# A change to a kernel

A Trainium2 kernel in raw Bass. Each change is traced through the code before it is run; then its result is given, and at the end why.

## The inputs

From the reference program:

~~~python
kernel_name = 'mk_flamingo_gated_d1_seqx_r8_0825c8'
~~~

The reference program's inputs, by name, type and shape:

~~~text
x: float32 [16, 64, 256]
ctx_1024: float32 [16, 64, 128]
g_xattn: float32 [1]
g_ffn: float32 [1]
L0_xattn_Wq: float32 [256, 2048]
L0_xattn_Wk: float32 [128, 2048]
L0_xattn_Wv: float32 [128, 2048]
L0_xattn_Wo: float32 [2048, 256]
L0_xattn_gq: float32 [128]
L0_xattn_gk: float32 [128]
L0_ffn_ln1_w: float32 [256]
L0_ffn_ln2_w: float32 [256]
L0_ffn_wq: float32 [256, 2048]
L0_ffn_wk: float32 [256, 2048]
L0_ffn_wv: float32 [256, 2048]
L0_ffn_wo: float32 [2048, 256]
L0_ffn_gate_w: float32 [16, 256]
L0_ffn_eg_w: float32 [16, 176, 256]
L0_ffn_eu_w: float32 [16, 176, 256]
L0_ffn_ed_w: float32 [16, 256, 176]
L0_ffn_sg_w: float32 [352, 256]
L0_ffn_su_w: float32 [352, 256]
L0_ffn_sd_w: float32 [256, 352]
~~~

## The kernel

This version passes the check below. Parts that the changes do not touch are left out, as marked.

~~~python
from contextlib import ExitStack
import concourse.bass as bass
from concourse import mybir
F32 = mybir.dt.float32
F32R = mybir.dt.float32r
ALU = mybir.AluOpType
ACT = mybir.ActivationFunctionType
AX = mybir.AxisListType.X
P = 128
LN_EXP = "natural_log_exp_and_others"
SEQ = 64
HALVES = 2
class Counter:
    def __init__(self, sem):
        self.sem, self.n = sem, 0
    def mark(self, instruction):
        instruction.then_inc(self.sem, 1)
        self.n += 1
    def link(self, engine, instruction):
        self.mark(instruction)
        engine.wait_ge(self.sem, self.n)
class Unit:
    def __init__(self, plan, kind, half, offset, j=0):
        self.plan, self.kind, self.half, self.offset, self.j = plan, kind, half, offset, j
        self.count = plan.counts[kind]
        self.i = j * 2 + offset
        before = half * self.count + offset
        self.parity = before % 2
# ... lines 29 to 32 left out
        self.last = self.static and self.i == self.count - 1
        self.very_first = self.first and half == 0
        self.deferred = kind == "a" and not (self.last and half == HALVES - 1)
        self.in_first_pair = self.static and self.i < 2 and half == 0
        self.stage_number = plan.stages.index((kind, half))
        self.needs_tokens, self.tokens_number = self.first, self.stage_number + 1
    def next(self):
        if not self.last:
            return Unit(self.plan, self.kind, self.half, self.offset + 1, self.j)
        if self.stage_number + 1 < len(self.plan.stages):
            return Unit(self.plan, *self.plan.stages[self.stage_number + 1], 0)
        return None
    def prev(self):
        if not self.first:
            return Unit(self.plan, self.kind, self.half, self.offset - 1, self.j)
        if self.stage_number:
            kind, half = self.plan.stages[self.stage_number - 1]
            return Unit(self.plan, kind, half, self.plan.counts[kind] - 1)
        return None
    def done(self, back=0):
        return self.j * 2 + (self.half * self.count + self.offset + 1 - back)
    def pair_number(self):
        return self.j + (self.half * (self.count // 2) + self.offset // 2 + 1)
    def loads(self):
        return self.pair * 16 + 16
class Plan:
    def __init__(self, stages, counts, straight, pieces):
        self.stages, self.counts, self.straight, self.pieces = stages, counts, straight, pieces
    def piece(self, u):
        return self.pieces.get((u.kind, u.half, u.i), (None, None)) if u.static else (None, None)
    def run(self, engine, kind, half, body):
        beside = [i for k, h, i in self.pieces if (k, h) == (kind, half)]
        looped = (min(beside + [self.straight[kind]]) - 1) // 2
        body(Unit(self, kind, half, 0))
        with engine.Fori(0, looped) as j:
            body(Unit(self, kind, half, 1, j))
            body(Unit(self, kind, half, 2, j))
        for i in range(1 + 2 * looped, self.counts[kind]):
            body(Unit(self, kind, half, i))
def plan_of(heads, chunks, shared_chunks):
    pieces = {}
    def beside(kind, half, start, names, step):
        for n, name in enumerate(names.split()):
            pieces[kind, half, start + n] = (name, step)
# ... lines 77 to 83 left out
    beside("m", 1, chunks - shared_chunks - 1, "blend", ("t", 1))
    stages = [(kind, half) for kind in "abm" for half in range(HALVES)]
    return Plan(stages, {"a": heads, "b": heads, "m": chunks},
                {"a": heads - 2, "b": heads - 2, "m": chunks - shared_chunks - 1}, pieces)
def flamingo_layer(nc, x, ctx_t, ctx, head_a, head_b, pair_v, chunk_m, small, out, shared_units):
    TOK, D = x.shape
    H = head_a.shape[0]
    C = ctx.shape[1]
    CH = chunk_m.shape[0]
    E = 16
    SETUP = 8
    TOP = 6
    WARM_UP = 20
    HT = TOK // HALVES
    NT = HT // P
    KD = D // P
    SPB = P // SEQ
    NS = HT // SEQ
    SCALE = float(P) ** -0.5
    UNITS = 2 * P // E
    GROUPS = 2
    SHARED = -(-shared_units // P)
    assert C == P and D == 2 * P and HT == 512
    AQ, AK, AV, AO = 0, D, 0, C
    A1, A2 = D + P, C + D
    B1, B2 = 2 * D, D
    PAIR = 2 * P
    MG, MU = 0, D
    M1, M2 = 2 * D, D
    SM_GQ, SM_GK, SM_LN1, SM_LN2, SM_GX, SM_GF, SM_GATE = 0, 1, 2, 4, 6, 7, 8
    SM_ID = SM_GATE + KD * E
    SM_MASK = SM_ID + P
    SM_TIE = SM_MASK + SEQ
    SM_W = SM_TIE + E * E
    with ExitStack() as stack:
        def sb(name, shape, dt=F32):
            return stack.enter_context(nc.sbuf_tensor(name, shape, dt))
        def psum(name):
            return stack.enter_context(nc.psum_tensor(name, [P, 512], F32))
        def sem(name):
            return stack.enter_context(nc.semaphore(name))
        sm = sb("sm", [P, SM_W])
        ident = sm[:, SM_ID:SM_ID + P]
        xs = sb("xs", [P, HALVES, NT, D])
        ys = sb("ys", [P, HALVES, NT, D])
        ctx_sb = sb("ctx_sb", [P, HALVES * NT, C])
        ctxt = sb("ctxt", [P, TOK])
        ctxt_hi, ctxt_lo = sb("ctxt_hi", [P, TOK], F32R), sb("ctxt_lo", [P, TOK], F32R)
        xt = sb("xt", [P, KD, HT])
        xt_hi = [sb(f"xt_hi{h}", [P, KD, HT], F32R) for h in range(HALVES)]
        xt_lo = [sb(f"xt_lo{h}", [P, KD, HT], F32R) for h in range(HALVES)]
        hn = sb("hn", [P, NT, D])
        ones, ones_of = sb("ones", [P, 1]), sb("ones_of", [P, SPB, P], F32R)
# ... lines 137 to 146 left out
        def halves_of(name, shape):
            return [[sb(f"{name}_{part}{p}", shape, F32R) for p in range(2)] for part in ("hi", "lo")]
        wq_hi, wq_lo = halves_of("wq", [P, D])
        wk_hi, wk_lo = halves_of("wk", [P, D])
        wo_hi, wo_lo = halves_of("wo", [P, D])
        raw_v = sb("raw_v", [P, KD * PAIR])
# ... lines 153 to 167 left out
        pv_hi, pv_lo = halves_of("pv", [P, HT])
        gs, gu, hh = sb("gs", [P, HT]), sb("gu", [P, HT]), sb("hh", [P, HT])
        unit_w = [sb(f"unit_w{h}", [P, GROUPS, HT]) for h in range(HALVES)]
        bn = sb("bn", [P, NT, 6])
        mv = sb("mv", [P, NT, 2])
# ... lines 173 to 182 left out
        ld_small, ld_ctx = sem("ld_small"), sem("ld_ctx")
        ld_ctxt = [sem(f"ld_ctxt{h}") for h in range(HALVES)]
        ld_x = [[sem(f"ld_x{h}_{t}") for t in range(NT)] for h in range(HALVES)]
        ld_a1 = [sem(f"ld_a1_{p}") for p in range(2)]
        ld_a2 = [sem(f"ld_a2_{p}") for p in range(2)]
# ... lines 188 to 193 left out
        def stage_sems(tag, names):
            return {n: sem(f"{tag}_{n}") for n in names.split()}
        A = stage_sems("a", "wq_hi wq_lo wk_hi wk_lo q_done k_done sq_q sq_k sq_k_hi sq_k_lo qt kt scores scaled max "
                       "sub exp sum inv norm_lo norm_hi t_done attn_t vo_done vo_hi vo_lo ssk_done ssq_done ln_q "
                       "ln_k ln_qk r_qk pv_done pv_hi pv_lo wo_done")
        B = stage_sems("b", "wq_hi wq_lo wk_hi wk_lo wv_hi wv_lo wo_hi wo_lo q_done k_done v_done qt kt vs scores scaled max sub exp sum inv norm_lo norm_hi t_done attn_t "
                       "pv_done pv_hi pv_lo wo_done")
        M = stage_sems("m", "wg_hi wg_lo wu_hi wu_lo wd_hi wd_lo g_done u_done silu weighted hh hh_hi hh_lo down")
        dve, act = Counter(sem("dve_step")), Counter(sem("act_step"))
# ... lines 203 to 217 left out
        def tiles(ap):
            return ap.rearrange("p (t n) -> p t n", t=NT)
        stages = {"a": A, "b": B, "m": M}
        plan = plan_of(H, CH, SHARED)
        STAGES = plan.stages
        PREP = {(step, half): n for n, (step, half) in enumerate((s_, h_) for s_ in "xyt" for h_ in range(HALVES))}
        piece_at, run_units = plan.piece, plan.run
        def first_unit(kind, half):
            return Unit(plan, kind, half, 0)
        def turn_banks(u):
            return (bank_p, {"a": bank_v, "b": bank_s, "m": bank_t}[u.kind])
        def gate_bank(u):
            return (bank_q, bank_v)[u.parity]
        def up_bank(u):
            return (bank_k, bank_s)[u.parity]
        block = stack.enter_context(nc.Block())
        @block.sync
        def _(sp):
            x_v = x.rearrange("(h t p) d -> h p t d", h=HALVES, p=P)
            out_v = out.rearrange("(h t p) d -> h p t d", h=HALVES, p=P)
            def load_a1(u):
                sp.dma_start(raw_a1[u.parity][:], head_a[bass.ds(u.i, 1), :, 0:A1].rearrange("h p n -> p (h n)")).then_inc(ld_a1[u.parity], 16)
            def load_a2(u):
                sp.dma_start(raw_a2[u.parity][:], head_a[bass.ds(u.i, 1), :, A1:A1 + A2].rearrange("h p n -> p (h n)")).then_inc(ld_a2[u.parity], 16)
            def load_b1(u):
                sp.dma_start(raw_b1[u.parity][:], head_b[bass.ds(u.i, 1), :, 0:B1].rearrange("h p n -> p (h n)")).then_inc(ld_b1[u.parity], 16)
            def load_b2(u):
                sp.dma_start(raw_b2[u.parity][:], head_b[bass.ds(u.i, 1), :, B1:B1 + B2].rearrange("h p n -> p (h n)")).then_inc(ld_b2[u.parity], 16)
            def load_v(first):
                pair = first.j + first.offset // 2
                sp.dma_start(raw_v[:], pair_v[bass.ds(pair, 1)].rearrange("h p n -> p (h n)")).then_inc(ld_v, 16)
            def load_m1(u):
                sp.dma_start(raw_m1[u.parity][:], chunk_m[bass.ds(u.i, 1), :, 0:M1].rearrange("h p n -> p (h n)")).then_inc(ld_m1[u.parity], 16)
            def load_m2(u):
                sp.dma_start(raw_m2[u.parity][:], chunk_m[bass.ds(u.i, 1), :, M1:M1 + M2].rearrange("h p n -> p (h n)")).then_inc(ld_m2[u.parity], 16)
            def load_x(half):
                for t in range(NT):
                    sp.dma_start(xs[:, half, t], x_v[half, :, t]).then_inc(ld_x[half][t], 16)
# ... lines 256 to 266 left out
            for i in range(2):
                load_b1(Unit(plan, "b", 0, i))
                load_b2(Unit(plan, "b", 0, i))
                load_m1(Unit(plan, "m", 0, i))
                load_m2(Unit(plan, "m", 0, i))
            def refill(kind, half, loads):
                def unit(u):
                    if kind == "b" and not u.odd:
                        sp.wait_ge(B["wv_lo"], u.pair_number() - 1)
                        load_v(u)
                    for load, users in loads:
                        for user in users:
                            sp.wait_ge(user, u.done(2))
                        load(u)
                count = plan.counts[kind]
                start = 0 if half else 2
                pairs = (count - start) // 2
                with sp.Fori(0, pairs) as j:
                    unit(Unit(plan, kind, half, start, j))
                    unit(Unit(plan, kind, half, start + 1, j))
                if (count - start) % 2:
                    unit(Unit(plan, kind, half, count - 1))
            refill("a", 0, [(load_a1, (A["wq_lo"], A["wk_lo"])), (load_a2, (A["vo_done"],))])
            refill("a", 1, [(load_a1, (A["wq_lo"], A["wk_lo"]))])
            for half in range(HALVES):
                refill("b", half, [(load_b1, (B["wq_lo"], B["wk_lo"])), (load_b2, (B["wo_lo"],))])
            for half in range(HALVES):
                refill("m", half, [(load_m1, (M["wg_lo"], M["wu_lo"])), (load_m2, (M["wd_lo"],))])
            for half in range(HALVES):
                for b in range(2):
                    sp.wait_ge(out_ready, 2 * half + b + 1)
                    sp.dma_start(out_v[half, :, 2 * b:2 * b + 2], xs[:, half, 2 * b:2 * b + 2]).then_inc(st_out, 16)
            sp.wait_ge(st_out, 16 * 2 * HALVES)
        @block.tensor
        def _(pe):
            def project(bank, w_hi, w_lo, m_hi, m_lo, chunks=KD):
                n = 0
                for k in range(chunks):
                    cols = slice(k * P, (k + 1) * P)
                    for w, m in ((w_hi, m_hi), (w_hi, m_lo), (w_lo, m_hi)):
                        last = nc.tensor.matmul(bank[:], w[:, cols], m(k), start=n == 0, stop=n == 3 * chunks - 1)
                        n += 1
                return last
            def tokens_hi(u):
                return lambda k: xt_hi[u.half][:, k, :]
            def tokens_lo(u):
                return lambda k: xt_lo[u.half][:, k, :]
            def clear_acc(u):
                if u.stage_number:
                    if u.kind == "m" and u.half:
                        pe.wait_ge(out_ready, 2)
                    else:
                        pe.wait_ge(acc_free, 2 * u.stage_number)
                for bank in acc:
                    last = nc.tensor.matmul(bank[:], zeros[:, 0:P], zeros[:], start=True, stop=True, skip_group_check=True)
            def output(u):
                if u.kind == "a":
                    pe.wait_ge(A["pv_lo"], u.done())
                    if u.half == 0:
                        pe.wait_ge(A["vo_lo"], u.done())
                    w_hi, w_lo = vo_hi[:, bass.ds(u.i, 1), :].squeeze(1), vo_lo[:, bass.ds(u.i, 1), :].squeeze(1)
                    done = A["wo_done"]
                elif u.kind == "b":
                    pe.wait_ge(B["pv_lo"], u.done())
                    pe.wait_ge(B["wo_lo"], u.done())
                    w_hi, w_lo = wo_hi[u.parity][:], wo_lo[u.parity][:]
                    done = B["wo_done"]
                else:
                    pe.wait_ge(M["hh_lo"], u.done())
                    pe.wait_ge(M["wd_lo"], u.done())
                    w_hi, w_lo = wo_hi[u.parity][:], wo_lo[u.parity][:]
                    done = M["down"]
                hi, lo = pv_hi[u.parity], pv_lo[u.parity]
                for t in range(NT):
                    tok = slice(t * P, (t + 1) * P)
                    for w, m in ((hi, w_hi), (hi, w_lo), (lo, w_hi)):
                        last = nc.tensor.matmul(acc[t // 2][:, (t % 2) * D:(t % 2 + 1) * D], w[:, tok], m,
                                                start=False, stop=True, skip_group_check=True)
                    if u.kind == "m" and u.last and t == 1:
                        last.then_inc(down_part, 1)
                last.then_inc(done, 1)
            def project_first(u):
                if u.needs_tokens:
                    pe.wait_ge(xt_lo_ready, u.tokens_number)
                if u.kind == "a":
                    pe.wait_ge(A["wq_lo"], u.done())
                    project(bank_q, wq_hi[u.parity], wq_lo[u.parity], tokens_hi(u), tokens_lo(u)).then_inc(A["q_done"], 1)
                elif u.kind == "b":
                    pe.wait_ge(B["wq_lo"], u.done())
                    project(bank_q, wq_hi[u.parity], wq_lo[u.parity], tokens_hi(u), tokens_lo(u)).then_inc(B["q_done"], 1)
                else:
                    if not u.in_first_pair:
                        pe.wait_ge(M["silu"], u.done(2))
                    pe.wait_ge(M["wg_lo"], u.done())
                    project(gate_bank(u), wq_hi[u.parity], wq_lo[u.parity], tokens_hi(u), tokens_lo(u)).then_inc(M["g_done"], 1)
                    if not u.in_first_pair:
                        pe.wait_ge(M["hh"], u.done(2))
                    pe.wait_ge(M["wu_lo"], u.done())
                    project(up_bank(u), wk_hi[u.parity], wk_lo[u.parity], tokens_hi(u), tokens_lo(u)).then_inc(M["u_done"], 1)
            def project_keys(u):
                if u.kind == "a":
                    pe.wait_ge(A["wk_lo"], u.done())
                    if u.needs_tokens:
                        pe.wait_ge(ctxt_lo_ready, u.half + 1)
                    toks = slice(u.half * HT, (u.half + 1) * HT)
                    project(bank_k, wk_hi[u.parity], wk_lo[u.parity], lambda k: ctxt_hi[:, toks], lambda k: ctxt_lo[:, toks], 1)\
                        .then_inc(A["k_done"], 1)
                elif u.kind == "b":
                    pe.wait_ge(B["wk_lo"], u.done())
                    project(bank_k, wk_hi[u.parity], wk_lo[u.parity], tokens_hi(u), tokens_lo(u)).then_inc(B["k_done"], 1)
            def project_values(first, second_tiles):
                number = first.pair_number()
                pe.wait_ge(B["wv_lo"], number)
                if second_tiles:
                    pe.wait_ge(B["vs"], number * 2 - 1)
                for b in range(NT // 2):
                    t = b + second_tiles * (NT // 2)
                    n = 0
                    for k in range(KD):
                        x_hi, x_lo = (x[first.half][:, k, t * P:(t + 1) * P] for x in (xt_hi, xt_lo))
                        cols = slice(k * PAIR, (k + 1) * PAIR)
                        for m, w in ((x_hi, wv_hi), (x_hi, wv_lo), (x_lo, wv_hi)):
                            last = nc.tensor.matmul(bank_v[:, b * PAIR:(b + 1) * PAIR], m, w[:, cols],
                                                    start=n == 0, stop=n == 3 * KD - 1)
                            n += 1
                last.then_inc(B["v_done"], 1)
            def value_out(u):
                pe.wait_ge(ld_a2[u.parity], u.loads())
                nc.tensor.matmul(bank_v[:, 0:D], raw_a2[u.parity][:, AV:AV + C], raw_a2[u.parity][:, AO:AO + D],
                                 start=True, stop=True).then_inc(A["vo_done"], 1)
            def norm_q(u):
                pe.wait_ge(A["sq_q"], u.done())
                for t in range(NT):
                    last = nc.tensor.matmul(bank_v[:, D + t:D + t + 1], sq_q[:, t * P:(t + 1) * P], ones[:],
                                            start=True, stop=True)
                last.then_inc(A["ssq_done"], 1)
            def norm_k(u):
                pe.wait_ge(A["sq_k_lo"], u.done())
                if not u.very_first:
                    pe.wait_ge(A["scaled"], u.done(1))
                for s in range(SPB):
                    for part, square in enumerate((sq_k_hi, sq_k_lo)):
                        keys = square[:].rearrange("p (t s k) -> p t s k", s=SPB, k=SEQ)[:, :, s, :]
                        first, final = s + part == 0, s + part == SPB
                        last = nc.tensor.matmul(bank_s[:, NT * SEQ:2 * NT * SEQ], ones_of[:, s, :], keys,
                                                start=first, stop=final)
                last.then_inc(A["ssk_done"], 1)
            def scores(u):
                stage = stages[u.kind]
                pe.wait_ge(stage["qt"], u.done())
                pe.wait_ge(stage["kt"], u.done())
                if u.kind == "a":
                    pe.wait_ge(A["ln_k"], u.done())
                for b in range(NS):
                    tok = slice(b * SEQ, (b + 1) * SEQ)
                    t, s = b // SPB, b % SPB
                    last = nc.tensor.matmul(bank_s[s * SEQ:(s + 1) * SEQ, t * SEQ:(t + 1) * SEQ], qt[:, tok], kt[:, tok],
                                            start=True, stop=True)
                last.then_inc(stage["scores"], 1)
            def turn_attn(u):
                stage = stages[u.kind]
                pe.wait_ge(stage["norm_hi"], u.done())
                for t in range(NT):
                    last = nc.tensor.transpose(bank_t[:, t * P:(t + 1) * P], attn[:, t, :], ident)
                last.then_inc(stage["t_done"], 1)
            def attn_values(u):
                stage = stages[u.kind]
                if u.kind == "a" and u.very_first:
                    pe.wait_ge(ld_ctx, 16)
                pe.wait_ge(stage["attn_t"], u.done())
                if u.kind == "b" and not u.odd:
                    pe.wait_ge(B["vs"], u.pair_number() * 2)
                for t in range(NT):
                    value = ctx_sb[:, u.half * NT + t, :] if u.kind == "a" else vs[:, t, u.odd * P:(u.odd + 1) * P]
                    last = nc.tensor.matmul(bank_p[:, t * P:(t + 1) * P], value, attn_t[:, t * P:(t + 1) * P],
                                            start=True, stop=True)
                last.then_inc(stage["pv_done"], 1)
            def turn_tokens(step, banks):
                pe.wait_ge(tok_ready, PREP[step] + 1)
                for k, bank in enumerate(banks):
                    for t in range(NT):
                        last = nc.tensor.transpose(bank[:, t * P:(t + 1) * P], hn[:, t, k * P:(k + 1) * P], ident)
                last.then_inc(pe_tr, 1)
            def prepare(u):
                piece, step = piece_at(u)
                if piece in ("turn", "spread") and u.kind == "b":
                    pe.wait_ge(B["scaled"], u.done())
                if piece == "turn":
                    turn_tokens(step, turn_banks(u))
                    return [(xt_lo_ready, PREP[step] + 1)]
                if piece == "logits":
                    pe.wait_ge(xt_ready, step[1] + 1)
                    pe.wait_ge(xt_lo_ready, PREP[step] + 1)
                    for t in range(NT):
                        for k in range(KD):
                            last = nc.tensor.matmul(bank_p[:, t * E:(t + 1) * E], xt[:, k, t * P:(t + 1) * P],
                                                    sm[:, SM_GATE + k * E:SM_GATE + (k + 1) * E],
                                                    start=k == 0, stop=k == KD - 1)
                    last.then_inc(pe_gate, 1)
                    return [(logits_sub, step[1] + 1)]
                if piece == "spread":
                    pe.wait_ge(cw_ready, step[1] + 1)
                    for g, bank in enumerate(turn_banks(u)):
                        experts = slice(g * E // GROUPS, (g + 1) * E // GROUPS)
                        for t in range(NT):
                            last = nc.tensor.transpose(bank[:, t * P:(t + 1) * P],
                                                       cw[:, t, experts, :].rearrange("p e n -> p (e n)"), ident)
                    last.then_inc(pe_cw, 1)
                    return [(unit_w_ready, step[1] + 1)]
                return []
            def head(u):
                prev, nxt = u.prev(), u.next()
                scores(u)
                if prev and prev.deferred:
                    attn_values(prev)
                if nxt.kind == "a":
                    project_keys(nxt)
                project_first(nxt)
                second_tiles = u.kind == "b" and not u.odd
                if second_tiles:
                    project_values(u, True)
                if u.kind == "a":
                    pe.wait_ge(A["ln_q"], u.done())
                if prev:
                    pe.wait_ge(stages[prev.kind]["pv_lo"], prev.done())
                held = prepare(u)
                if prev:
                    output(prev)
                if nxt.kind == "b" and not second_tiles:
                    project_keys(nxt)
                values_of_a = u.kind == "a" and u.half == 0
                if values_of_a and not held:
                    value_out(u)
                if nxt.kind == "a":
                    norm_k(nxt)
                turn_attn(u)
                if nxt.kind == "b" and second_tiles:
                    project_keys(nxt)
                for semaphore, value in held:
                    pe.wait_ge(semaphore, value)
                if values_of_a and held:
                    value_out(u)
                if nxt.kind == "a":
                    norm_q(nxt)
                if nxt.kind == "b" and not second_tiles:
                    project_values(nxt, False)
                if not u.deferred:
                    attn_values(u)
                if u.first:
                    clear_acc(u)
            def chunk(u):
                prev, nxt = u.prev(), u.next()
                if u.very_first:
                    output(prev)
                if nxt:
                    project_first(nxt)
                prepare(u)
                if u.first:
                    clear_acc(u)
                output(u)
            pe.wait_ge(setup_pool, SETUP)
            for _ in range(WARM_UP):
                nc.tensor.matmul(bank_s[:], zeros[:, 0:P], zeros[:], start=True, stop=True)
            pe.wait_ge(ld_small, 16)
            start = first_unit("a", 0)
            project_keys(start)
            turn_tokens(("x", 0), (bank_p, bank_t))
            for _ in range(WARM_UP // 2):
                nc.tensor.matmul(bank_s[:], zeros[:, 0:P], zeros[:], start=True, stop=True)
            project_first(start)
            norm_q(start)
            norm_k(start)
            for kind, half in STAGES:
                run_units(pe, kind, half, chunk if kind == "m" else head)
        @block.scalar
        def _(act_e):
            def rough_root(step):
                act_e.wait_ge(var_ready, PREP[step] + 1)
                act.link(act_e, nc.scalar.activation(st[:, 1, :], st[:, 0, :], ACT.Ln))
                nc.scalar.activation(st[:, 1, :], st[:, 1, :], ACT.Exp, scale=-0.5).then_inc(rough, 1)
            def mean_squares(source):
                for t in range(NT):
                    act.link(act_e, nc.scalar.activation(junk[:], source[:, t, :], ACT.Square, scale=float(D) ** -0.5,
                                                         accum_out=ms[:, t:t + 1]))
            def root_of_squares():
                act.link(act_e, nc.scalar.activation(st[:, 1, :], ms[:], ACT.Ln, bias=eps6[:, 0:1]))
                nc.scalar.activation(st[:, 1, :], st[:, 1, :], ACT.Exp, scale=-0.5).then_inc(rough, 1)
            def take_tokens(step, banks):
                kind, half = step
                act_e.wait_ge(pe_tr, PREP[step] + 1)
                if kind == "t" and half:
                    act_e.wait_ge(pe_gate, half)
                for k, bank in enumerate(banks):
                    def take(target):
                        if kind == "x":
                            return nc.scalar.activation(target[:, k, :], bank[:], ACT.Copy)
                        col = (SM_LN1 if kind == "y" else SM_LN2) + k
                        return nc.scalar.activation(target[:, k, :], bank[:], ACT.Identity, scale=sm[:, col:col + 1])
                    if kind == "t":
                        last = take(xt)
                    take(xt_hi[half]).then_inc(xt_hi_ready, 1)
                if kind == "t":
                    last.then_inc(xt_ready, 1)
            def prepare(u):
                piece, step = piece_at(u)
                if piece == "norm":
                    rough_root(step)
                if piece == "root":
                    if u.kind == "m":
                        act_e.preload_act_table_set(LN_EXP)
                    root_of_squares()
                if piece == "sums":
                    if step[0] == "y":
                        act_e.wait_ge(y_ready, step[1] + 1)
                    else:
                        act_e.wait_ge(acc_free, STAGES.index(("b", step[1])) * 2 + 2)
                    mean_squares(ys[:, step[1]])
                if piece == "turn":
                    take_tokens(step, turn_banks(u))
                if piece == "logits":
                    act_e.wait_ge(logits_sub, step[1] + 1)
                    nc.scalar.activation(rt[:, 1], rt[:, 0], ACT.Exp).then_inc(logits_exp, 1)
                if piece == "spread":
                    act_e.wait_ge(pe_cw, step[1] + 1)
                    for g, bank in enumerate(turn_banks(u)):
                        last = nc.scalar.activation(unit_w[step[1]][:, g, :], bank[:], ACT.Copy)
                    last.then_inc(unit_w_ready, 1)
            def square_q(u):
                act_e.wait_ge(A["q_done"], u.done())
                nc.scalar.activation(sq_q[:], bank_q[:], ACT.Square, scale=SCALE).then_inc(A["sq_q"], 1)
            def square_k(u):
                act_e.wait_ge(A["k_done"], u.done())
                nc.scalar.activation(sq_k[:], bank_k[:], ACT.Square, scale=SCALE).then_inc(A["sq_k"], 1)
                nc.scalar.activation(sq_k_hi[:], bank_k[:], ACT.Square, scale=SCALE).then_inc(A["sq_k_hi"], 1)
            def take_k(u):
                if u.kind == "a":
                    nc.scalar.activation(kt[:], bank_k[:], ACT.Identity, scale=gqk[:, 0:1]).then_inc(A["kt"], 1)
                if u.kind == "b":
                    act_e.wait_ge(B["k_done"], u.done())
                    nc.scalar.activation(kt[:], bank_k[:], ACT.Copy).then_inc(B["kt"], 1)
            def take_v(first, second_tiles):
                act_e.wait_ge(B["v_done"], first.pair_number() * 2 - (not second_tiles))
                at = second_tiles * (NT // 2)
                nc.scalar.activation(vs[:, at:at + NT // 2, :], bank_v[:].rearrange("p (t n) -> p t n", n=PAIR),
                                     ACT.Copy).then_inc(B["vs"], 1)
            def log_q(u):
                act_e.wait_ge(A["ssq_done"], u.done())
                nc.scalar.activation(ln_q[:], bank_v[:, D:D + NT], ACT.Ln, bias=eps5[:, 0:1]).then_inc(A["ln_q"], 1)
            def log_k(u):
                act_e.wait_ge(A["ssk_done"], u.done())
                nc.scalar.activation(ln_k[:], tiles(bank_s[:, NT * SEQ:2 * NT * SEQ]), ACT.Ln, bias=eps5[:, 0:1])\
                    .then_inc(A["ln_k"], 1)
            def roots(u):
                act_e.wait_ge(A["ln_qk"], u.done())
                nc.scalar.activation(r_qk[:], ln_qk[:], ACT.Exp, scale=-0.5).then_inc(A["r_qk"], 1)
            def take_values(u):
                stage = stages[u.kind]
                act_e.wait_ge(stage["pv_done"], u.done())
                nc.scalar.activation(pv_hi[u.parity][:], bank_p[:], ACT.Copy).then_inc(stage["pv_hi"], 1)
            def gate(u):
                act_e.wait_ge(M["g_done"], u.done())
                if not u.very_first:
                    act_e.wait_ge(M["weighted"], u.done(1))
                nc.scalar.activation(gs[:], gate_bank(u)[:], ACT.Silu).then_inc(M["silu"], 1)
            def split_hidden(u):
                act_e.wait_ge(M["hh"], u.done())
                if not u.in_first_pair:
                    act_e.wait_ge(M["down"], u.done(2))
                nc.scalar.activation(pv_hi[u.parity][:], hh[:], ACT.Copy).then_inc(M["hh_hi"], 1)
            def head(u):
                stage, nxt = stages[u.kind], u.next()
                if u.prev() and u.prev().deferred:
                    take_values(u.prev())
                if nxt.kind == "a":
                    square_k(nxt)
                act_e.wait_ge(stage["sub"], u.done())
                nc.scalar.activation(ex[:], sc_sub[:], ACT.Exp).then_inc(stage["exp"], 1)
                if nxt.kind == "a":
                    square_q(nxt)
                if nxt.kind == "m":
                    gate(nxt)
                if nxt.kind == "m" or nxt.next().kind == "m":
                    split_up(nxt.next(), u)
                second_tiles = u.kind == "b" and not u.odd
                if second_tiles:
                    take_v(u, True)
                prepare(u)
                if not second_tiles:
                    take_k(nxt)
                if nxt.kind == "a":
                    log_k(nxt)
                act_e.wait_ge(stage["t_done"], u.done())
                nc.scalar.activation(attn_t[:], bank_t[:], ACT.Copy).then_inc(stage["attn_t"], 1)
                if second_tiles:
                    take_k(nxt)
                if nxt.kind == "a":
                    log_q(nxt)
                if u.kind == "a" and u.half == 0:
                    act_e.wait_ge(A["vo_done"], u.done())
                    nc.scalar.activation(vo_hi[:, bass.ds(u.i, 1), :].squeeze(1), bank_v[:, 0:D], ACT.Copy)\
                        .then_inc(A["vo_hi"], 1)
                if not u.deferred:
                    take_values(u)
                if nxt.kind == "b" and not second_tiles:
                    take_v(nxt, False)
                if nxt.kind == "a":
                    roots(nxt)
            def split_down(u):
                if not u.in_first_pair:
                    act_e.wait_ge(M["down"], u.done(2))
                act_e.wait_ge(ld_m2[u.parity], u.loads())
                nc.scalar.activation(wo_hi[u.parity][:], raw_m2[u.parity][:], ACT.Copy).then_inc(M["wd_hi"], 1)
            def split_up(u, user):
                act_e.wait_ge(M["u_done"] if user.kind == "m" else B["k_done"], user.done())
                act_e.wait_ge(ld_m1[u.parity], u.loads())
                nc.scalar.activation(wk_hi[u.parity][:], raw_m1[u.parity][:, MU:MU + D], ACT.Copy).then_inc(M["wu_hi"], 1)
            def chunk(u):
                nxt = u.next()
                after = nxt.next() if nxt else None
                if u.very_first:
                    split_hidden(u)
                    split_down(u)
                if nxt:
                    gate(nxt)
                    split_down(nxt)
                if after:
                    split_up(after, u)
                if nxt:
                    split_hidden(nxt)
                prepare(u)
            def split_context(half):
                act_e.wait_ge(ld_ctxt[half], 16)
                toks = slice(half * HT, (half + 1) * HT)
                nc.scalar.activation(ctxt_hi[:, toks], ctxt[:, toks], ACT.Copy).then_inc(ctxt_hi_ready, 1)
            act_e.wait_ge(ld_small, 16)
            nc.scalar.activation(tg[:], sm[:, SM_GX:SM_GF + 1], ACT.Tanh).then_inc(setup_act, 1)
            act_e.preload_act_table_set(LN_EXP)
            split_context(0)
            act_e.wait_ge(setup_dve, 1)
            act_e.wait_ge(setup_pool, SETUP)
            rough_root(("x", 0))
            start = first_unit("a", 0)
            square_k(start)
            take_k(start)
            take_tokens(("x", 0), (bank_p, bank_t))
            square_q(start)
            log_q(start)
            log_k(start)
            roots(start)
            split_context(1)
            for kind, half in STAGES:
                run_units(act_e, kind, half, chunk if kind == "m" else head)
        @block.vector
        def _(v):
            def link(ins):
                dve.link(v, ins)
            roots_taken = Counter(rough)
            def await_root():
                roots_taken.n += 1
                v.wait_ge(rough, roots_taken.n)
            def refined_root():
                link(nc.vector.tensor_tensor(st[:, 3, :], st[:, 0, :], st[:, 1, :], ALU.mult))
                link(nc.vector.tensor_tensor(st[:, 4, :], st[:, 3, :], st[:, 1, :], ALU.mult))
                link(nc.vector.tensor_scalar(st[:, 5, :], st[:, 4, :], -0.5, 1.5, ALU.mult, ALU.add))
                link(nc.vector.tensor_tensor(st[:, 2, :], st[:, 1, :], st[:, 5, :], ALU.mult))
            def per_expert(ap):
                return ap.unsqueeze(2).to_broadcast([P, NT, E])
            mine = rt[:, 2].unsqueeze(3).to_broadcast([P, NT, E, E])
            others = rt[:, 2].unsqueeze(2).to_broadcast([P, NT, E, E])
            def prepare_piece(piece, step, u=None):
                if not piece:
                    return
                kind, half = step
# ... lines 740 to 809 left out
            def split_pv(u):
                stage = stages[u.kind]
                v.wait_ge(stage["pv_hi"], u.done())
                nc.vector.tensor_tensor(pv_lo[u.parity][:], bank_p[:], pv_hi[u.parity][:], ALU.subtract).then_inc(stage["pv_lo"], 1)
            def softmax(u):
# ... lines 815 to 825 left out
                nc.vector.tensor_reduce(sc_max[:], sc[:], AX, ALU.max).then_inc(stage["max"], 1)
                if u.prev() and u.prev().deferred:
                    split_pv(u.prev())
                v.wait_ge(stage["max"], u.done())
                nc.vector.tensor_tensor(sc_sub[:], sc[:], sc_max[:].unsqueeze(2).to_broadcast([P, NT, SEQ]),
# ... lines 831 to 841 left out
            def take_q(u):
                if u.kind == "a":
                    v.wait_ge(A["sq_q"], u.done())
                    nc.vector.tensor_copy(qt[:], bank_q[:]).then_inc(A["qt"], 1)
                if u.kind == "b":
                    v.wait_ge(B["q_done"], u.done())
                    nc.vector.tensor_copy(qt[:], bank_q[:]).then_inc(B["qt"], 1)
            def split_first(u, user):
                if user:
                    v.wait_ge(M["g_done"] if user.kind == "m" else stages[user.kind]["q_done"], user.done())
                if u.kind == "a":
                    v.wait_ge(ld_a1[u.parity], u.loads())
                    nc.vector.tensor_copy(wq_hi[u.parity][:], raw_a1[u.parity][:, AQ:AQ + D]).then_inc(A["wq_hi"], 1)
                elif u.kind == "b":
                    v.wait_ge(ld_b1[u.parity], u.loads())
                    nc.vector.tensor_copy(wq_hi[u.parity][:], raw_b1[u.parity][:, 0:D]).then_inc(B["wq_hi"], 1)
                else:
                    v.wait_ge(ld_m1[u.parity], u.loads())
                    nc.vector.tensor_copy(wq_hi[u.parity][:], raw_m1[u.parity][:, MG:MG + D]).then_inc(M["wg_hi"], 1)
            def split_second(u, user):
                if user:
                    v.wait_ge(M["u_done"] if user.kind == "m" else stages[user.kind]["k_done"], user.done())
                if u.kind == "a":
                    nc.vector.tensor_copy(wk_hi[u.parity][:, 0:P], raw_a1[u.parity][:, AK:AK + P]).then_inc(A["wk_hi"], 1)
                elif u.kind == "b":
                    nc.vector.tensor_copy(wk_hi[u.parity][:], raw_b1[u.parity][:, D:2 * D]).then_inc(B["wk_hi"], 1)
            def split_values(first):
                number = first.pair_number()
                if not first.very_first:
                    v.wait_ge(B["v_done"], (number - 1) * 2)
                v.wait_ge(ld_v, number * 16)
                nc.vector.tensor_copy(wv_hi[:], raw_v[:]).then_inc(B["wv_hi"], 1)
            def split_out(u):
                if not u.in_first_pair:
                    v.wait_ge(B["wo_done"], u.done(2))
                v.wait_ge(ld_b2[u.parity], u.loads())
                nc.vector.tensor_copy(wo_hi[u.parity][:], raw_b2[u.parity][:]).then_inc(B["wo_hi"], 1)
            def weigh_gate(u):
                if u.needs_tokens:
                    v.wait_ge(unit_w_ready, u.half + 1)
                if u.static and u.i >= CH - SHARED:
                    weights = ones[:].to_broadcast([P, HT])
                else:
                    weights = unit_w[u.half][:, u.offset % GROUPS, :]
                v.wait_ge(M["silu"], u.done())
                nc.vector.tensor_tensor(gu[:], gs[:], weights, ALU.mult).then_inc(M["weighted"], 1)
            def multiply_up(u):
                v.wait_ge(M["weighted"], u.done())
                v.wait_ge(M["u_done"], u.done())
                if not u.very_first:
                    v.wait_ge(M["hh_hi"], u.done(1))
                nc.vector.tensor_tensor(hh[:], up_bank(u)[:], gu[:], ALU.mult).then_inc(M["hh"], 1)
            def split_hidden(u):
                v.wait_ge(M["hh_hi"], u.done())
                nc.vector.tensor_tensor(pv_lo[u.parity][:], hh[:], pv_hi[u.parity][:], ALU.subtract).then_inc(M["hh_lo"], 1)
            def read_acc(last):
                kind, half = last.kind, last.half
                if kind != "m":
                    v.wait_ge(stages[kind]["wo_done"], last.done())
                for b in range(2):
                    two = slice(2 * b, 2 * b + 2)
                    part = acc[b][:].rearrange("p (t d) -> p t d", d=D)
                    if kind == "m" and b == 0:
                        v.wait_ge(down_part, half + 1)
                    if kind == "m" and b == 1:
                        v.wait_ge(M["down"], last.done())
                    if kind == "b":
                        add = nc.vector.tensor_tensor(ys[:, half, two], part, ys[:, half, two], ALU.add)
                    else:
                        gate = tg[:, 0:1] if kind == "a" else tg[:, 1:2]
                        add = nc.vector.scalar_tensor_tensor(xs[:, half, two], part, gate, xs[:, half, two],
                                                             ALU.mult, ALU.add)
                    add.then_inc(out_ready if kind == "m" else acc_free, 1)
                if kind != "m":
                    v.wait_ge(acc_free, STAGES.index((kind, half)) * 2 + 2)
            def head(u):
                prev, nxt = u.prev(), u.next()
                after = nxt.next()
                softmax(u)
                turning = piece_at(u)[0] == "turn"
                if turning:
                    prepare_piece(*piece_at(u), u)
                take_q(nxt)
                split_first(after, u)
                if after.kind != "m":
                    split_second(after, u)
                if nxt.kind == "m":
                    weigh_gate(nxt)
                    multiply_up(nxt)
                if u.first and prev:
                    read_acc(prev)
                if not turning:
                    prepare_piece(*piece_at(u), u)
                if u.kind == "b":
                    split_out(u)
                if u.kind == "a" and u.half == 0:
                    v.wait_ge(A["vo_hi"], u.done())
                    this = bass.ds(u.i, 1)
                    nc.vector.tensor_tensor(vo_lo[:, this, :].squeeze(1), bank_v[:, 0:D], vo_hi[:, this, :].squeeze(1),
                                            ALU.subtract).then_inc(A["vo_lo"], 1)
                if after.kind == "b" and not after.odd:
                    split_values(after)
                if not u.deferred:
                    split_pv(u)
            def chunk(u):
                nxt = u.next()
                after = nxt.next() if nxt else None
                if u.very_first:
                    read_acc(u.prev())
                    split_hidden(u)
                if after:
                    split_first(after, u)
                with_scalar = piece_at(u)[0] in ("turn", "logits", "spread")
                if not with_scalar:
                    prepare_piece(*piece_at(u), u)
                if nxt:
                    weigh_gate(nxt)
                    multiply_up(nxt)
                if nxt:
                    split_hidden(nxt)
                if with_scalar:
                    prepare_piece(*piece_at(u), u)
                if u.last:
                    read_acc(u)
            prepare_piece("stats", ("x", 0))
            v.wait_ge(ld_small, 16)
            v.wait_ge(setup_pool, SETUP)
            nc.vector.scalar_tensor_tensor(gqk[:], sm[:, SM_GQ:SM_GQ + 1], SCALE, sm[:, SM_GK:SM_GK + 1],
                                           ALU.mult, ALU.mult).then_inc(setup_dve, 1)
            start = first_unit("a", 0)
            split_first(start, None)
            split_second(start, None)
            v.wait_ge(setup_act, 1)
            prepare_piece("norm", ("x", 0))
            prepare_piece("turn", ("x", 0))
            take_q(start)
            split_first(start.next(), None)
            split_second(start.next(), None)
            for kind, half in STAGES:
                run_units(v, kind, half, chunk if kind == "m" else head)
        @block.gpsimd
        def _(pool):
            def rest(lo, raw, hi, signal):
                nc.gpsimd.tensor_tensor(lo, raw, hi, ALU.subtract).then_inc(signal, 1)
            def split_first(u):
                if u.kind == "a":
                    pool.wait_ge(A["wq_hi"], u.done())
                    rest(wq_lo[u.parity][:], raw_a1[u.parity][:, AQ:AQ + D], wq_hi[u.parity][:], A["wq_lo"])
                elif u.kind == "b":
                    pool.wait_ge(B["wq_hi"], u.done())
                    rest(wq_lo[u.parity][:], raw_b1[u.parity][:, 0:D], wq_hi[u.parity][:], B["wq_lo"])
                else:
                    pool.wait_ge(M["wg_hi"], u.done())
                    rest(wq_lo[u.parity][:], raw_m1[u.parity][:, MG:MG + D], wq_hi[u.parity][:], M["wg_lo"])
            def split_second(u):
                if u.kind == "a":
                    pool.wait_ge(A["wk_hi"], u.done())
                    rest(wk_lo[u.parity][:, 0:P], raw_a1[u.parity][:, AK:AK + P], wk_hi[u.parity][:, 0:P], A["wk_lo"])
                elif u.kind == "b":
                    pool.wait_ge(B["wk_hi"], u.done())
                    rest(wk_lo[u.parity][:], raw_b1[u.parity][:, D:2 * D], wk_hi[u.parity][:], B["wk_lo"])
                else:
                    pool.wait_ge(M["wu_hi"], u.done())
                    rest(wk_lo[u.parity][:], raw_m1[u.parity][:, MU:MU + D], wk_hi[u.parity][:], M["wu_lo"])
            def split_values(first):
                pool.wait_ge(B["wv_hi"], first.pair_number())
                rest(wv_lo[:], raw_v[:], wv_hi[:], B["wv_lo"])
            def split_out(u):
                if u.kind == "b":
                    pool.wait_ge(B["wo_hi"], u.done())
                    rest(wo_lo[u.parity][:], raw_b2[u.parity][:], wo_hi[u.parity][:], B["wo_lo"])
                else:
                    pool.wait_ge(M["wd_hi"], u.done())
                    rest(wo_lo[u.parity][:], raw_m2[u.parity][:], wo_hi[u.parity][:], M["wd_lo"])
            def split_squares(u):
                if u.kind == "a":
                    pool.wait_ge(A["sq_k_hi"], u.done())
                    rest(sq_k_lo[:], sq_k[:], sq_k_hi[:], A["sq_k_lo"])
            def add_logs(u):
                pool.wait_ge(A["ln_k"], u.done())
                pool.wait_ge(A["ln_q"], u.done())
                nc.gpsimd.tensor_tensor(ln_qk[:], ln_k[:], ln_q[:].unsqueeze(2).to_broadcast([P, NT, SEQ]), ALU.add)\
                    .then_inc(A["ln_qk"], 1)
            def head(u):
                nxt = u.next()
                after = nxt.next()
                split_squares(nxt)
                split_first(after)
                split_second(after)
                if nxt.kind == "a":
                    add_logs(nxt)
                if u.kind == "b":
                    split_out(u)
                if after.kind == "b" and not after.odd:
                    split_values(after)
            def chunk(u):
                nxt = u.next()
                after = nxt.next() if nxt else None
                if u.very_first:
                    split_out(u)
                if after:
                    split_first(after)
                    split_second(after)
                if nxt:
                    split_out(nxt)
# ... lines 1047 to 1055 left out
            def split_context(half):
                pool.wait_ge(ctxt_hi_ready, half + 1)
                toks = slice(half * HT, (half + 1) * HT)
                rest(ctxt_lo[:, toks], ctxt[:, toks], ctxt_hi[:, toks], ctxt_lo_ready)
# ... lines 1060 to 1070 left out
_INS = ["x", "ctx_t", "ctx", "head_a", "head_b", "pair_v", "chunk_m", "small"]
def lay_out(i, np):
# ... lines 1073 to 1075 left out
    D = x.shape[1]
    ctx = a["ctx_1024"].reshape(x.shape[0], -1)
    C = ctx.shape[1]
    K = D // P
    def in_heads(w, chunks):
        h = w.shape[1] // P
        return w.reshape(chunks, P, h, P).transpose(2, 1, 0, 3).reshape(h, P, chunks * P)
    def out_heads(w):
        return w.reshape(-1, P, w.shape[1])
# ... lines 1085 to 1091 left out
    E, I, _ = a["L0_ffn_eg_w"].shape
    units = 2 * P // E
    def in_chunks(experts, shared):
        e = experts.reshape(2, E // 2, I // units, units, D).transpose(2, 0, 1, 3, 4).reshape(E * I, D)
        pad = np.zeros((-shared.shape[0] % P, D), f)
        return np.concatenate([e, shared, pad])
# ... lines 1098 to 1111 left out
def kernel(**inputs):
    import concourse.bacc as bacc
    import numpy as np
    from concourse.bass_utils import run_bass_kernel_spmd
    laid = {k: np.ascontiguousarray(v) for k, v in lay_out(inputs, np).items()}
    nc = bacc.Bacc("TRN2", target_bir_lowering=False, num_devices=1)
    aps = [nc.dram_tensor(f"in_{n}", laid[n].shape, mybir.dt.from_np(laid[n].dtype), kind="ExternalInput").ap() for n in _INS]
    out = nc.dram_tensor("out", laid["x"].shape, F32, kind="ExternalOutput").ap()
    flamingo_layer(nc, *aps, out, inputs["L0_ffn_sg_w"].shape[0])
    r = run_bass_kernel_spmd(nc, [{f"in_{n}": laid[n] for n in _INS}], core_ids=[0])
    return r.results[0]["out"].reshape(inputs["x"].shape)
~~~

## The check

Each version is built for the chip and then run in the instruction-level simulator with its race detector on. The run must end, and the outputs must be finite and agree with the reference within bounds. A version can fail by a data race, a semaphore race, a deadlock, NaN or inf, wrong values, a read of memory that it has not written, or a refusal by the build. The simulator fills memory that was never written with NaN and refuses most reads of bytes that still belong to an earlier tile.

## Change 1, to the kernel above

~~~diff
--- before.py
+++ after.py
@@ -345,6 +345,16 @@
                     if u.kind == "m" and u.last and t == 1:
                         last.then_inc(down_part, 1)
                 last.then_inc(done, 1)
+            def project_gate(u):
+                if not u.in_first_pair:
+                    pe.wait_ge(M["silu"], u.done(2))
+                pe.wait_ge(M["wg_lo"], u.done())
+                project(gate_bank(u), wq_hi[u.parity], wq_lo[u.parity], tokens_hi(u), tokens_lo(u)).then_inc(M["g_done"], 1)
+            def project_up(u):
+                if not u.in_first_pair:
+                    pe.wait_ge(M["hh"], u.done(2))
+                pe.wait_ge(M["wu_lo"], u.done())
+                project(up_bank(u), wk_hi[u.parity], wk_lo[u.parity], tokens_hi(u), tokens_lo(u)).then_inc(M["u_done"], 1)
             def project_first(u):
                 if u.needs_tokens:
                     pe.wait_ge(xt_lo_ready, u.tokens_number)
@@ -355,14 +365,8 @@
                     pe.wait_ge(B["wq_lo"], u.done())
                     project(bank_q, wq_hi[u.parity], wq_lo[u.parity], tokens_hi(u), tokens_lo(u)).then_inc(B["q_done"], 1)
                 else:
-                    if not u.in_first_pair:
-                        pe.wait_ge(M["silu"], u.done(2))
-                    pe.wait_ge(M["wg_lo"], u.done())
-                    project(gate_bank(u), wq_hi[u.parity], wq_lo[u.parity], tokens_hi(u), tokens_lo(u)).then_inc(M["g_done"], 1)
-                    if not u.in_first_pair:
-                        pe.wait_ge(M["hh"], u.done(2))
-                    pe.wait_ge(M["wu_lo"], u.done())
-                    project(up_bank(u), wk_hi[u.parity], wk_lo[u.parity], tokens_hi(u), tokens_lo(u)).then_inc(M["u_done"], 1)
+                    project_gate(u)
+                    project_up(u)
             def project_keys(u):
                 if u.kind == "a":
                     pe.wait_ge(A["wk_lo"], u.done())
@@ -517,8 +521,10 @@
             def chunk(u):
                 prev, nxt = u.prev(), u.next()
                 if u.very_first:
+                    project_gate(nxt)
                     output(prev)
-                if nxt:
+                    project_up(nxt)
+                elif nxt:
                     project_first(nxt)
                 prepare(u)
                 if u.first:
@@ -672,7 +678,9 @@
                 if nxt.kind == "a":
                     roots(nxt)
             def split_down(u):
-                if not u.in_first_pair:
+                if u.in_first_pair:
+                    act_e.wait_ge(B["wo_done"], Unit(plan, "b", HALVES - 1, H - 2 + u.i).done())
+                else:
                     act_e.wait_ge(M["down"], u.done(2))
                 act_e.wait_ge(ld_m2[u.parity], u.loads())
                 nc.scalar.activation(wo_hi[u.parity][:], raw_m2[u.parity][:], ACT.Copy).then_inc(M["wd_hi"], 1)
@@ -947,10 +955,11 @@
                 nxt = u.next()
                 after = nxt.next() if nxt else None
                 if u.very_first:
-                    read_acc(u.prev())
                     split_hidden(u)
                 if after:
                     split_first(after, u)
+                if u.very_first:
+                    read_acc(u.prev())
                 with_scalar = piece_at(u)[0] in ("turn", "logits", "spread")
                 if not with_scalar:
                     prepare_piece(*piece_at(u), u)
~~~

### Trace

1. The hunks, in order.
 - PE: `project_gate` and `project_up` are new. They touch `gate_bank`/`up_bank`, `M["silu"]`, `M["hh"]`, `wg_lo`, `wu_lo`, `g_done`, `u_done`.
 - PE `project_first`: its m branch now calls the two in the old order.
 - PE `chunk`, first chunk only: gate of chunk 1, then `output(prev)`, then up of chunk 1.
 - ACT `split_down`: for the first pair, a new wait on `B["wo_done"]` before `wo_hi` is written.
 - DVE `chunk`, first chunk only: `read_acc(u.prev())` moves behind `split_hidden(u)` and `split_first(after, u)`.

2. The m branch of `project_first`. The two bodies carry the same four waits, two projections and two increments as the removed lines. `pe.wait_ge(xt_lo_ready, u.tokens_number)` stays in front. The only calls that skip it are `project_gate(nxt)` and `project_up(nxt)` in the first chunk, where nxt is chunk 1. `needs_tokens` equals `first`, so chunk 1 never took that wait, and chunk 0 took it in the last b head. The assignments of `static` and `first` are left out; the names and the calls agree with this reading.

3. PE in the first chunk, u = m(0,0), nxt = m(0,1), prev = b(1,H-1). Chunk 1 has parity 1, so the gate bank is `bank_v` and the up bank is `bank_s`. Does the earlier gate projection overwrite values in `bank_v` that ACT still has to read? The b values leave by `take_v`, which increments `B["vs"]`. For the even head of a pair, `attn_values` has `pe.wait_ge(B["vs"], u.pair_number() * 2)`, and b heads are not deferred, so PE has passed this wait for the last pair in head H-2. No values are projected in head H-1: it is odd and the next unit is an m. The b turn banks are `bank_p` and `bank_s`, and value_out belongs to kind a. The early write is ordered by the `vs` wait.

4. Can the wait `M["wg_lo"]` >= 2 hang now that it precedes `output(prev)`? The producer is DVE `split_first(after, u)` in head H-1, with after = m(0,1). It waits `q_done` of head H-1 (value 2H) and `ld_m1[1]` >= 16, which was loaded at the start. It comes before that head's `split_pv(u)`. Pool then makes `wg_lo` in its head H-1, first after `split_squares`, which does nothing for an m. Nothing there needs `wo_done` = 2H. `wq_hi[1]` was last read by b unit 2H-1, whose parity is also 1, and `q_done` covers that reader.

5. The up projection stays behind `output(prev)`. `bank_s` held the scores of head H-1; `turn_attn(u)` waited `norm_hi` of that head, which follows the softmax's reading. The softmax is partly left out, but this place in PE order is the old one. `wu_lo` >= 2 comes from ACT `split_up(nxt.next(), u)` in head H-1, which waits `k_done` of that head, followed by Pool. No new cycle.

6. What the old order gave ACT implicitly: `gate(nxt)` waited `g_done` = 2, which followed `output(prev)` on PE, and `split_down(nxt)` came after. The Trainium skill's tensor page says matmuls start and complete in program order, so `g_done` = 2 used to imply that the last b output had read `wo_hi[1]`. That implication is now gone. Does the new wait replace it?
 `Unit(plan, "b", HALVES - 1, H - 2 + u.i).done()` with j = 0 is H + (H-2+i) + 1 = 2H-1+i.
 For i = 0 that is 2H-1: the output of b unit number 2H-2, parity 0, which reads `wo_hi[0]`. For i = 1 it is 2H: unit 2H-1, parity 1, which reads `wo_hi[1]`. Chunk i has parity i, so target and reader agree, for odd H too. `wo_done` is incremented only by PE, once per b unit, 2H in all, so the value is reached exactly.

7. Does the new wait close a cycle? `output(b H-2)` runs in PE head H-1, so 2H-1 is met before the chunks. 2H needs `output(prev)` in the first chunk, which waits `pv_lo` and `wo_lo` of head H-1. Those come from ACT `take_values`, DVE `split_pv` and Pool `split_out`, all in head H-1 and ahead of ACT `split_down(m1)`. In front of `output(prev)` stands only the gate, closed in step 4. In Fori bodies the units are not static, so `done(2)` on `down` remains; chunk 1 is prepared from chunk 0's static `next()`, so `in_first_pair` holds there and `u.i` is a plain integer.

8. Other buffers that relied on `g_done` following `output(prev)`.
 - `pv_hi[1]`: ACT `split_hidden(m1)` waits `hh` = 2; DVE makes that after `u_done` = 2, which PE issues after `output(prev)`. Ordered.
 - `pv_lo[1]`: DVE writes it after `hh_hi` = 2, the same chain.
 - `wo_lo[1]`: Pool waits `wd_hi` = 2, which now follows `wo_done` = 2H.
 - `gs`: `weighted` >= 1 is still waited before the second Silu.
 - `wk_hi[0]` for chunk 2: `split_up` waits `u_done` = 1, from head H-1.

9. DVE: `split_hidden(m0)` now runs before `read_acc`'s wait on `wo_done` = 2H. It writes `pv_lo[0]`, last read by `output(b H-2)`. Is that reader ordered? DVE waits `hh_hi` = 1; ACT issued that after waiting `t_done` of head H-1, and on PE `turn_attn(u)` stands behind `output(prev)` in that head. In-order completion closes it. ACT's own write of `pv_hi[0]` has the same cover.

10. DVE `split_first(m2, m0)` before `read_acc`: it writes `wq_hi[0]`, released by `g_done` = 1, which itself needed Pool's `wg_lo` = 1. It waits for the second load of `raw_m1[0]`, 32. SP loads that after `wg_lo` >= 1 and `wu_lo` >= 1, behind the b refills, which need at most earlier b units. It does not wait for `acc_free`, so no cycle arises though `acc_free` = 8 now comes after it.

11. The accumulators: PE `clear_acc(u)` at stage 4 waits `acc_free` >= 8, and four `read_acc` calls give 2 each. `read_acc(b,1)` still waits `wo_done` = 2H, and PE clears only after 8. The gate projection writes `bank_v`, not `acc`. DVE's `prepare_piece` call in chunk 0 still follows `read_acc`, with its final `acc_free` wait, and ACT's "sums" for a `t` step waits on `acc_free`. The pieces in `prepare_piece` are left out, but their place behind `read_acc` is kept.

12. `gu` and `hh` for chunk 1: `weigh_gate(m1)` follows `split_hidden(m0)`, whose `hh_hi` = 1 wait implies that `multiply_up(m0)` completed. `multiply_up(m1)` waits `hh_hi` >= 1 itself. No operand changes engine or memory, and no tensor or semaphore is added.

13. Weighing up: no fault has appeared. The riskiest new access is ACT's write of `wo_hi[1]`, no longer covered by `g_done`; it is closed by the new `act_e.wait_ge(B["wo_done"], ...)` with value 2H. Next is the early matmul into `bank_v`, closed by `pe.wait_ge(B["vs"], u.pair_number() * 2)`. The forecast is a pass; the remaining risk lies in the unprinted lines.

Verdict before the run: it passes the check (chance of passing: 92 in 100).

### Result

The version passed the check.

## Why change 1 passed

A near version failed with a data race:

~~~text
RaceCondition: Single-core race (core 0)
WRITE(wo_hi1) without proper synchronization with prior op READ(wo_hi1) which is PE instruction #3221, but this WRITE is only synchronized with PE instructions through #3220.
Prior Instruction I-3292 :  PE Matmult wait:S[b_wo_lo]>=32 out=[dt.float32@acc0_set:[[512, 128], [1, 256]]] in=[dt.float32r@wo_hi1_set:[[256, 128], [1, 256]], dt.float32r@pv_hi1_set:[[512, 128], [1, 128]]] start_tensor_calc=False stop_tensor_calc=True tile_size=(128, 128) tile_position=(0, 0) 
[cut]
~~~

From that version to this one:

~~~diff
--- before.py
+++ after.py
@@ -679,5 +679,7 @@
                     roots(nxt)
             def split_down(u):
-                if not u.in_first_pair:
+                if u.in_first_pair:
+                    act_e.wait_ge(B["wo_done"], Unit(plan, "b", HALVES - 1, H - 2 + u.i).done())
+                else:
                     act_e.wait_ge(M["down"], u.done(2))
                 act_e.wait_ge(ld_m2[u.parity], u.loads())
~~~

The change moves `project_gate(nxt)` ahead of `output(prev)` in the first chunk. `M["g_done"]` = 2, which ACT awaits in `gate(nxt)` before `split_down(nxt)`, therefore no longer implies that the last b output has read `wo_hi[1]`. The new line `act_e.wait_ge(B["wo_done"], Unit(plan, "b", HALVES - 1, H - 2 + u.i).done())` restores that order.

The near version lacked that line. Its message names WRITE(wo_hi1) against the PE read #3221, with the write synchronized only through #3220. The reader waits `b_wo_lo` >= 32 and multiplies `pv_hi1` by `wo_hi1` into `acc0`: the first matmul of `output(prev)` for the last b unit. So 2H = 32 and H = 16. #3220 is likely the gate projection's last matmul, and the writer `split_down(m1)`.

The value is 16 + (14 + i) + 1 = 31 + i: 31 frees `wo_hi[0]`, 32 frees `wo_hi[1]`. In the earlier kernel `output(prev)` stood before `project_first(nxt)`, so `g_done` covered the read; the Trainium skill's tensor page has matmuls complete in program order. The deciding rule, that a write must be ordered after an earlier read, comes from the message. A chip was not run.

The trace in hindsight. The forecast was right. Step 6 decided it: it found that `g_done` had lost its cover and recounted the replacement as 2H-1+i, which is 31 and 32 with the message's H = 16, matching parities 0 and 1. Step 7 showed that the wait closes no cycle.

Steps 2 and 7 rest on the left-out assignments of `static` and `first`; the load counts 16 and 32 in steps 4 and 10 rest on the left-out `pair`; step 11 rests on `prepare_piece`, and step 5 partly on the left-out softmax. The pass settles, for the simulator, the doubts about `bank_v`, `pv_lo[0]` and the moved `read_acc`.

To carry over. When a PE projection is moved ahead of an output, list every buffer whose overwrite was released by that projection's semaphore, and check that a new wait counts the exact last reader for each parity.
